# A change to a kernel

A Trainium2 kernel in Tile. Each change is traced through the code before it is run; then its result is given, and at the end why.

## The inputs

From the reference program:

~~~python
kernel_name = 'mk_prb_d1_jaxref_r4_515a58'
~~~

The reference program's inputs, by name, type and shape:

~~~text
L0_attn_hidden_states: float32 [1, 2048, 512]
L0_attn_w_qkv: float32 [1536, 512]
L0_attn_w_o: float32 [512, 512]
L0_ffn_gate_W_packed: int32 [4096, 256]
L0_ffn_gate_scales: float32 [4096, 16]
L0_ffn_up_W_packed: int32 [4096, 256]
L0_ffn_up_scales: float32 [4096, 16]
L0_ffn_down_W_packed: int32 [512, 2048]
L0_ffn_down_scales: float32 [512, 128]
~~~

## The kernel

This version passes the check below.

~~~python
import math
from contextlib import ExitStack
import concourse.bass as bass
import concourse.tile as tile
from concourse import mybir
from concourse._compat import with_exitstack
from concourse.masks import make_causal_mask, make_identity
F16 = mybir.dt.float16
BF16 = mybir.dt.bfloat16
F32 = mybir.dt.float32
F32R = mybir.dt.float32r
I32 = mybir.dt.int32
AF = mybir.ActivationFunctionType
ALU = mybir.AluOpType
AX = mybir.AxisListType
PSUM = bass.MemoryType.PSUM
P = 128
S = 2048
H = 512
HEADS = 16
D = H // HEADS
NT = S // P
TB = 512
NTB = S // TB
NK = H // P
NOG = H // P
NP = HEADS // 2
FF = 4096
GN = 512
NG = FF // GN
NC = GN // P
EPS = 1e-5
MASKED = -3.0e38
GELU_A = math.sqrt(0.044715)
GELU_B = 0.7978845608028654
SPLIT = 2.0**-12
HIGH = 0xFFFFF000 - (1 << 32)
HIGH_SCALE = (1.0 + SPLIT) / 4.0
MIXED_SCALE = -0.25 / SPLIT
STEPS = NTB * (NTB + 1) * 2
@with_exitstack
def block_kernel(
    ctx: ExitStack,
    tc: tile.TileContext,
    x: bass.AP,
    w_qk: bass.AP,
    w_v: bass.AP,
    w_o: bass.AP,
    packed: bass.AP,
    scales: bass.AP,
    out: bass.AP,
):
    nc = tc.nc
    const = ctx.enter_context(tc.tile_pool(name="const", bufs=1))
    ident = const.tile([P, P], F32, tag="ident", name="ident")
    make_identity(nc, ident)
    mask_qk = const.tile([P, TB], F32, tag="mask_qk", name="mask_qk")
    nc.vector.memset(mask_qk[:, : TB - P], 0.0)
    make_causal_mask(nc, mask_qk[:, TB - P :], mask_val=MASKED)
    ident_h = const.tile([P, P], BF16, tag="ident_h", name="ident_h")
    nc.vector.tensor_copy(ident_h, ident)
    ones_h = const.tile([P, P], BF16, tag="ones_h", name="ones_h")
    nc.vector.memset(ones_h, 1.0)
    ones = const.tile([P, D], F32, tag="ones", name="ones")
    nc.vector.memset(ones, 1.0)
    late = ctx.enter_context(tc.tile_pool(name="late", bufs=1, side="right"))
    aT = [
        [late.tile([P, TB], F32, tag=f"aT{og}_{b}", name=f"aT{og}_{b}") for b in range(NTB)]
        for og in range(NOG)
    ]
    norm_stack = ExitStack()
    norm = norm_stack.enter_context(tc.tile_pool(name="norm", bufs=1, side="right"))
    xnT = [norm.tile([P, NK, TB], F32, tag=f"xnT{b}", name=f"xnT{b}") for b in range(NTB)]
    with (
        tc.manual_schedule(),
        tc.tile_pool(name="small", bufs=4) as small,
        tc.tile_pool(name="wa", bufs=2) as wa,
        tc.tile_pool(name="vals", bufs=1) as vals,
        tc.tile_pool(name="qk", bufs=8) as qkp,
        tc.tile_pool(name="tops", bufs=4) as topsp,
        tc.tile_pool(name="neg", bufs=6) as negp,
        tc.tile_pool(name="probs", bufs=4) as probs,
        tc.tile_pool(name="sums", bufs=5) as sump,
        tc.tile_pool(name="clip", bufs=2) as clipp,
        tc.tile_pool(name="ps_s", bufs=3, space=PSUM) as ps_s,
        tc.tile_pool(name="ps_t", bufs=3, space=PSUM) as ps_t,
        tc.tile_pool(name="ps_m", bufs=1, space=PSUM) as ps_m,
    ):
        turn = [0]
        def spare(dtype, name):
            i = (turn[0] + 1) % 2
            return ps_m.tile([P, TB], dtype, tag=f"m{i}", name=name)
        v = [vals.tile([P, 4, H], F32, tag=f"v{b}", name=f"v{b}") for b in range(NTB)]
        parts = [vals.tile([P, 4, P], BF16, tag=f"parts{i}", name=f"parts{i}") for i in range(4)]
        for i in range(4):
            nc.gpsimd.memset(parts[i], 0.0)
        def load_qk(og):
            w = wa.tile([P, NK, 2, P], F32, tag="wqk", name=f"wqk{og}")
            nc.sync.dma_start(out=w, in_=w_qk[og].rearrange("p (k a o) -> p k a o", k=NK, a=2))
            return w
        qT, kT = {}, {}
        def project(og, b, which):
            w = wqk[og]
            ps = spare(F32, f"ps_qk{og}_{b}_{which}")
            for k in range(NK):
                nc.tensor.matmul(
                    ps,
                    lhsT=w[:, k, which, :],
                    rhs=xnT[b][:, k, :],
                    start=(k == 0),
                    stop=(k == NK - 1),
                )
            t = qkp.tile([P, TB], F32, tag=f"qk{which}", name=f"qk{which}_{og}_{b}")
            (qT, kT)[which][og, b] = t
            if which == 0:
                nc.scalar.activation(t, ps, AF.Copy, scale=1.0 / math.sqrt(D))
            else:
                nc.scalar.copy(t, ps)
        items = [(p, qb) for p in range(NP) for qb in range(NTB)]
        units = []
        for p, qb in items:
            units += [(p, qb, i, c) for i in range(4) for c in range(qb)]
            units += [(p, qb, i, qb) for i in reversed(range(4))]
        steps = [(p, qb, kt) for p, qb in items for kt in range(4 * qb + 4)]
        left = {(p, qb): 4 * (qb + 1) for p, qb in items}
        tops, negs = {}, {}
        def rows_of(p, h):
            j = 2 * (p % 2) + h
            return slice(D * j, D * (j + 1))
        def score_rows(n):
            p, qb, i, c = units[n]
            w = TB if c < qb else (i + 1) * P
            tiles = []
            for h in range(2):
                rows = rows_of(p, h)
                ps = ps_s.tile([P, TB], F32, tag="s", name=f"ps_s{n}_{h}")
                nc.tensor.matmul(
                    ps[:, :w],
                    lhsT=qT[p // 2, qb][rows, i * P : (i + 1) * P],
                    rhs=kT[p // 2, c][rows, :w],
                    start=True,
                    stop=True,
                )
                tiles.append(ps)
            return tiles
        def maxima(n, tiles):
            p, qb, i, c = units[n]
            if (p, qb) not in tops:
                tops[p, qb] = topsp.tile([P, 4, 2, NTB], F32, tag="tops", name=f"tops{p}_{qb}")
            w = TB if c < qb else (i + 1) * P
            for h, ps in enumerate(tiles):
                top = tops[p, qb][:, i, h, c : c + 1]
                if c == qb:
                    nc.vector.tensor_tensor_reduce(
                        ps[:, :w], ps[:, :w], mask_qk[:, TB - w :], 1.0, MASKED,
                        ALU.add, ALU.max, top,
                    )
                else:
                    nc.vector.tensor_reduce(top, ps[:, :w], AX.X, ALU.max)
            left[p, qb] -= 1
            if left[p, qb] == 0:
                split(n, p, qb)
        due = []
        def split(n, p, qb):
            negm = negp.tile([P, 4, 2], F32, tag="negm", name=f"negm{p}_{qb}")
            nc.vector.tensor_reduce(
                negm, tops[p, qb][:, :, :, : qb + 1], AX.X, ALU.max, negate=True
            )
            buf = parts[2 * (p % 2) + len(negs) % 2]
            part = buf.rearrange("p i (h w) -> p i h w", h=4)[:, :, 2 * (p % 2) : 2 * (p % 2) + 2]
            copy = buf.rearrange("p i (h w) -> p i h w", h=4)[:, :, :2] if p == NP - 1 else None
            for j in range(3):
                nc.gpsimd.tensor_copy(part[:, :, :, j], negm)
                if copy is not None:
                    nc.gpsimd.tensor_copy(copy[:, :, :, j], part[:, :, :, j])
                if j < 2:
                    nc.gpsimd.tensor_tensor(negm, negm, part[:, :, :, j], ALU.subtract)
            due.append((n + 3, p, qb, buf))
        def rows_from_parts():
            _, p, qb, buf = due.pop(0)
            pt = spare(BF16, f"pm{p}_{qb}")
            for i in range(4):
                nc.tensor.transpose(pt[:, i * P : (i + 1) * P], buf[:, i, :], ident_h)
            negs[p, qb] = negp.tile([P, TB], BF16, tag="neg", name=f"neg{p}_{qb}")
            nc.scalar.copy(negs[p, qb], pt)
        def copy_last():
            for b in range(NTB):
                for t, src in ((qT, qT[NOG - 1, b]), (kT, kT[NOG - 1, b])):
                    which = "01"[t is kT]
                    t[NOG, b] = qkp.tile([P, TB], F32, tag=f"qk{which}", name=f"qk{which}c{b}")
                    nc.sync.dma_start(out=t[NOG, b][:64], in_=src[64:])
        def score_cols(n, other=False):
            p, qb, kt = steps[n]
            c0 = max(0, kt - 4 * qb) * P
            tiles = []
            pool = ps_s if other else ps_t
            for h in range(2):
                first = rows_of(0 if other else p, h).start
                rows = slice(first, first + 3)
                ps = pool.tile([P, TB], F32, tag="s" if other else "t", name=f"ps_t{n}_{h}")
                nc.tensor.matmul(
                    ps[:, c0:],
                    lhsT=ones_h[rows, :],
                    rhs=negs[p, qb][rows, c0:],
                    start=True,
                    stop=False,
                )
                tiles.append(ps)
            return tiles
        def add_scores(n, tiles, other=False):
            p, qb, kt = steps[n]
            c0 = max(0, kt - 4 * qb) * P
            og = NOG if other else p // 2
            for h, ps in enumerate(tiles):
                rows = rows_of(0 if other else p, h)
                nc.tensor.matmul(
                    ps[:, c0:],
                    lhsT=kT[og, kt // 4][rows, (kt % 4) * P : (kt % 4 + 1) * P],
                    rhs=qT[og, qb][rows, c0:],
                    start=False,
                    stop=True,
                )
        def exponentials(n, tiles):
            p, qb, kt = steps[n]
            c0 = max(0, kt - 4 * qb) * P
            prob = probs.tile([P, 2, TB], F32, tag="prob", name=f"prob{n}")
            if kt < 4 * qb:
                for h, ps in enumerate(tiles):
                    nc.scalar.activation(prob[:, h, :], ps, AF.Exp)
                return prob
            clip = clipp.tile([P, 2, P], F32, tag="clip", name=f"clip{n}")
            for h, ps in enumerate(tiles):
                nc.scalar.activation(clip[:, h], ps[:, c0 : c0 + P], AF.Relu, scale=-1.0)
                if c0 + P < TB:
                    nc.scalar.activation(prob[:, h, c0 + P :], ps[:, c0 + P :], AF.Exp)
            diag = prob[:, :, c0 : c0 + P]
            nc.scalar.activation(diag, clip, AF.Exp, scale=-1.0)
            nc.gpsimd.affine_select(
                out=diag,
                in_=diag,
                compare_op=ALU.is_ge,
                fill=0.0,
                base=0,
                pattern=[[0, 2], [1, P]],
                channel_multiplier=-1,
            )
            return prob
        avs, sums = {}, {}
        def attend(n, prob):
            p, qb, kt = steps[n]
            if kt == 0:
                turn[0] = (NTB * p + qb) % 2
                avs[p, qb] = ps_m.tile([P, TB], F32, tag=f"m{turn[0]}", name=f"av{p}_{qb}")
            av = avs[p, qb]
            c0 = max(0, kt - 4 * qb) * P
            for h in range(4):
                head = 2 * p + h % 2
                nc.tensor.matmul(
                    av[D * h : D * (h + 1), c0:],
                    lhsT=v[kt // 4][:, kt % 4, D * head : D * (head + 1)] if h < 2 else ones,
                    rhs=prob[:, h % 2, c0:],
                    start=(kt == 0),
                    stop=(kt == 4 * qb + 3),
                )
            if kt == 4 * qb + 3:
                full.append((p, qb))
        full, invert = [], []
        def keep_attention():
            p, qb = full.pop(0)
            av = avs[p, qb]
            og, half = p // 2, slice(64 * (p % 2), 64 * (p % 2 + 1))
            if p % 2 == 0:
                sums[og, qb] = sump.tile([P, TB], F32, tag="sums", name=f"sums{og}_{qb}")
            nc.scalar.copy(aT[og][qb][half], av[:64])
            nc.vector.tensor_copy(sums[og, qb][half], av[64:])
            if p % 2 == 1:
                invert.extend((og, qb, i) for i in range(4))
        def normalize_attention():
            og, qb, i = invert.pop(0)
            part = sums[og, qb][:, i * P : (i + 1) * P]
            nc.vector.reciprocal(part, part)
            dst = aT[og][qb][:, i * P : (i + 1) * P]
            nc.gpsimd.tensor_tensor(dst, dst, part, ALU.mult)
        wqk = {0: None}
        with (
            tc.tile_pool(name="x", bufs=1) as xp,
            tc.tile_pool(name="xn", bufs=2) as xnp,
        ):
            xs = []
            for t in range(NT):
                xt = xp.tile([P, H], F32, tag=f"x{t % 8}", name=f"x{t}")
                nc.sync.dma_start(out=xt, in_=x[t * P : (t + 1) * P, :])
                xs.append(xt)
                if t == 3:
                    wqk[0] = load_qk(0)
                    wv = xp.tile([P, NK, H], F32, tag="wv", name="wv")
                    nc.sync.dma_start(out=wv, in_=w_v.rearrange("p (k o) -> p k o", k=NK))
            wqk[1] = load_qk(1)
            mvs, rstds = {}, {}
            def statistics(b):
                mv = small.tile([P, 4, 2], F32, tag="mv", name=f"mv{b}")
                for i in range(4):
                    st = small.tile([P, 6], F32, tag="st", name=f"st{b}_{i}")
                    nc.vector.bn_stats(st, xs[4 * b + i])
                    nc.vector.bn_aggr(mv[:, i, :], st)
                ve = small.tile([P, 4], F32, tag="ve", name=f"ve{b}")
                nc.vector.tensor_scalar(ve, mv[:, :, 1], EPS, None, ALU.add)
                sd = small.tile([P, 4], F32, tag="sd", name=f"sd{b}")
                nc.scalar.activation(sd, ve, AF.Sqrt)
                q = small.tile([P, 4], F32, tag="q", name=f"q{b}")
                nc.vector.reciprocal(q, sd)
                nc.vector.tensor_tensor(q, q, ve, ALU.mult)
                nc.vector.tensor_tensor(q, q, sd, ALU.add)
                nc.vector.tensor_scalar(q, q, 0.5, None, ALU.mult)
                rstd = small.tile([P, 4], F32, tag="rstd", name=f"rstd{b}")
                nc.vector.reciprocal(rstd, q)
                mvs[b], rstds[b] = mv, rstd
            def normalize(b, i):
                xn = xnp.tile([P, NK, 8, 16], F32, tag="xn", name=f"xn{b}_{i}")
                nc.vector.tensor_scalar(
                    xn,
                    xs[4 * b + i].rearrange("p (b r k) -> p k r b", b=16, r=8),
                    mvs[b][:, i, 0:1],
                    rstds[b][:, i : i + 1],
                    ALU.subtract,
                    ALU.mult,
                )
                pt = ps_t.tile([P, TB], F32, tag="t", name=f"ptx{b}_{i}")
                for k in range(NK):
                    nc.tensor.transpose(
                        pt[:, k * P : (k + 1) * P], xn[:, k].rearrange("p r b -> p (r b)"), ident
                    )
                nc.scalar.copy(
                    xnT[b][:, :, i * P : (i + 1) * P],
                    pt.rearrange("p (k t) -> p k t", k=NK),
                )
            def project_values(t):
                ps = ps_m.tile([P, H], F32, tag="m0", name=f"ps_v{t}")
                for k in range(NK):
                    nc.tensor.matmul(
                        ps,
                        lhsT=xnT[t // 4][:, k, (t % 4) * P : (t % 4 + 1) * P],
                        rhs=wv[:, k, :],
                        start=(k == 0),
                        stop=(k == NK - 1),
                    )
                nc.scalar.copy(v[t // 4][:, t % 4, :], ps)
            statistics(0)
            for i in range(4):
                normalize(0, i)
            done = 0
            for b in range(NTB):
                if b + 1 < NTB:
                    statistics(b + 1)
                project(0, b, 0)
                if b + 1 < NTB:
                    normalize(b + 1, 0)
                project(0, b, 1)
                for i in range(4):
                    if i > 0 and b + 1 < NTB:
                        normalize(b + 1, i)
                    for n in range(done, done + b + 1):
                        if due and n >= due[0][0]:
                            rows_from_parts()
                        ps = score_rows(n)
                        if n == done:
                            project_values(4 * b + i)
                        maxima(n, ps)
                    done += b + 1
        pending, waiting = [], False
        last = len(steps) - STEPS
        for n, (p, qb, kt) in enumerate(steps[:last]):
            og, own = p // 2, n % (2 * STEPS)
            if due and n + STEPS >= due[0][0]:
                rows_from_parts()
            ps = score_cols(n)
            ps_max = score_rows(n + STEPS)
            add_scores(n, ps)
            if len(pending) == 2:
                attend(*pending.pop(0))
            prob = exponentials(n, ps)
            maxima(n + STEPS, ps_max)
            if waiting:
                keep_attention()
            waiting = bool(full)
            pending.append((n, prob))
            if invert and kt < 4 * qb:
                normalize_attention()
            if og + 1 < NOG and own % 4 == 0 and 4 <= own <= 32:
                project(og + 1, own // 8 if own % 8 else own // 8 - 1, (own // 4) % 2)
            if own == 36 and og + 2 < NOG:
                wqk[og + 2] = load_qk(og + 2)
            if n == last - STEPS:
                copy_last()
        while due:
            rows_from_parts()
        for n in range(last, len(steps), 2):
            two = [score_cols(n), score_cols(n + 1, other=True)]
            add_scores(n, two[0])
            add_scores(n + 1, two[1], other=True)
            for _ in range(2):
                attend(*pending.pop(0))
            for i in range(2):
                pending.append((n + i, exponentials(n + i, two[i])))
            if waiting:
                keep_attention()
            waiting = bool(full)
            if invert:
                normalize_attention()
        while pending:
            attend(*pending.pop(0))
        while full:
            keep_attention()
        while invert:
            normalize_attention()
    lmp = ctx.enter_context(tc.tile_pool(name="lm", bufs=1, reuse_waits="tile"))
    accp = ctx.enter_context(tc.tile_pool(name="acc", bufs=1, reuse_waits="tile"))
    wdp = ctx.enter_context(tc.tile_pool(name="wd", bufs=2, reuse_waits="tile"))
    stage = ctx.enter_context(tc.tile_pool(name="stage", bufs=3, reuse_waits="tile"))
    tp = ctx.enter_context(tc.tile_pool(name="deq", bufs=2, reuse_waits="tile"))
    gup = ctx.enter_context(tc.tile_pool(name="gu", bufs=4, reuse_waits="tile"))
    ps_f = ctx.enter_context(tc.tile_pool(name="ps_f", bufs=8, space=PSUM))
    def bank(name):
        return ps_f.tile([P, TB], F32, tag="f", name=name)
    W = 2 * P
    def load_words(g, m, j):
        words = packed[g].rearrange("p (m c n) -> p m c n", m=3, c=2)[:, m]
        scale = scales[g].rearrange("b (m n) -> b m n", m=3)[:, m]
        pk = stage.tile([P, W], I32, tag="pk", name=f"pk{g}_{m}_{j}")
        if m < 2:
            cols = slice(j * P, (j + 1) * P)
            nc.sync.dma_start(out=pk.rearrange("p (c n) -> p c n", c=2), in_=words[:, :, cols])
        else:
            cols = slice((j % 2) * W, (j % 2 + 1) * W)
            nc.sync.dma_start(out=pk, in_=words[:, j // 2, cols])
        n = cols.stop - cols.start
        sc = stage.tile([P, W], F32, tag="sc", name=f"sc{g}_{m}_{j}")
        for r in range(8):
            nc.sync.dma_start(out=sc[16 * r : 16 * (r + 1), :n], in_=scale[:, cols])
        return pk, sc
    gu, wd = {}, {}
    def piece(g, m, j, staged):
        key = f"{g}_{m}_{j}"
        pk, sc = staged
        code = tp.tile([P, W], I32, tag="code", name=f"code{key}")
        nc.vector.tensor_scalar(code, pk, 0xFF, None, ALU.bitwise_and)
        yield 0.29
        spread = tp.tile([P, W], I32, tag="spread", name=f"spread{key}")
        nc.vector.scalar_tensor_tensor(
            spread, code, 12, code, ALU.logical_shift_left, ALU.bitwise_or
        )
        yield 0.43
        y = tp.tile([P, W], I32, tag="code", name=f"y{key}")
        nc.vector.tensor_scalar(
            y, spread, 9, 0x0E000E00, ALU.logical_shift_left, ALU.bitwise_and
        )
        yield 0.29
        nc.vector.tensor_scalar(y, y, 0x40004000, None, ALU.bitwise_or)
        yield 0.29
        nc.vector.tensor_scalar(
            spread, spread, 12, 0x80008000 - (1 << 32), ALU.logical_shift_left, ALU.bitwise_and
        )
        yield 0.29
        y16 = y.bitcast(F16)
        mag = tp.tile([P, W], I32, tag="mag", name=f"mag{key}")
        mag16 = mag.bitcast(F16)
        nc.vector.tensor_scalar(mag16, y16, 4.0, -4.0, ALU.min, ALU.add)
        yield 0.29
        nc.vector.tensor_tensor(mag16, mag16, y16, ALU.add)
        yield 0.43
        nc.vector.tensor_tensor(mag, mag, spread, ALU.bitwise_or)
        if m == 2:
            cols = slice((j % 2) * W, (j % 2 + 1) * W)
            for nib in range(2):
                c = 2 * (j // 2) + nib
                if (g, c) not in wd:
                    wd[g, c] = wdp.tile([P, H], F32, tag=f"wd{nib}", name=f"wd{g}_{c}")
                codes = mag16.rearrange("p (n nib) -> p nib n", nib=2)[:, nib]
                nc.gpsimd.tensor_tensor(wd[g, c][:, cols], codes, sc, ALU.mult)
            yield 0.43
            return
        w = tp.tile([P, NK, P], F32, tag="w", name=f"w{key}")
        for c in range(2):
            nc.gpsimd.tensor_tensor(
                w[:, 2 * c : 2 * c + 2],
                mag16.rearrange("p (c n nib) -> p c nib n", c=2, nib=2)[:, c],
                sc[:, :P].unsqueeze(1).to_broadcast([P, 2, P]),
                ALU.mult,
            )
        yield 0.43
        yield None
        parts = gup.tile([P, 3, NK, P], F32R, tag="gu", name=f"gu{key}")
        high = tp.tile([P, NK, P], F32, tag="high", name=f"high{key}")
        nc.vector.tensor_scalar(high.bitcast(I32), w.bitcast(I32), HIGH, None, ALU.bitwise_and)
        nc.gpsimd.tensor_tensor(parts[:, 1], w, high, ALU.subtract)
        nc.scalar.activation(parts[:, 2], high, AF.Copy, scale=SPLIT)
        nc.scalar.copy(parts[:, 0], high)
        nc.gpsimd.tensor_tensor(
            parts[:, 2], parts[:, 2].bitcast(F32), parts[:, 1].bitcast(F32), ALU.subtract
        )
        gu[g, m, j] = parts
        yield 0.43
    pieces = [(0, 0, 0), (0, 1, 0), (0, 2, 0)]
    for g in range(NG):
        for j in range(0, NC, 2):
            pieces += [(g, 0, j + 1), (g, 1, j + 1), (g, 2, j + 1)]
            h, i = (g, j + 2) if j + 2 < NC else (g + 1, 0)
            if h < NG:
                pieces += [(h, 0, i), (h, 1, i), (h, 2, i)]
    staged = []
    def fetch():
        if pieces:
            staged.append((pieces[0], load_words(*pieces.pop(0))))
    def weights():
        rest, made = None, 0
        while True:
            if made < limit[0]:
                key, words = staged.pop(0)
                ops = piece(*key, words)
                for i, cost in enumerate(ops):
                    if cost is None:
                        break
                    yield cost
                    if i == 3 and rest is not None:
                        yield from rest
                        rest = None
                fetch()
                made += 1
                if key[1] < 2:
                    rest = ops
            else:
                if rest is not None:
                    yield from rest
                    rest = None
                yield None
    work = weights()
    budget, limit = [0.0], [3]
    def advance(us):
        budget[0] = min(budget[0] + us, us + 0.3)
        while budget[0] > 0:
            cost = next(work)
            if cost is None:
                return
            budget[0] -= cost
    def need(made):
        while not made():
            assert next(work) is not None
    lm = [lmp.tile([P, 2, NK, TB], F32R, tag=f"lm{b}", name=f"lm{b}") for b in range(NTB)]
    xh = {}
    def end(rest):
        if rest is not None:
            for _ in rest:
                pass
    def token_rest(b, k):
        x, low, mixed = xnT[b][:, k], lm[b][:, 0, k], lm[b][:, 1, k]
        high = tp.tile([P, TB], F32, tag="high", name=f"highx{b}_{k}")
        nc.vector.tensor_scalar(high.bitcast(I32), x.bitcast(I32), HIGH, None, ALU.bitwise_and)
        nc.gpsimd.tensor_tensor(low, x, high, ALU.subtract)
        yield
        nc.vector.scalar_tensor_tensor(
            mixed, high, SPLIT, low.bitcast(F32), ALU.mult, ALU.subtract
        )
        nc.scalar.activation(low, low.bitcast(F32), AF.Copy, scale=1.0 / SPLIT)
    def token_high(b, k):
        xh[b, k] = late.tile([P, TB], F32R, tag=f"aT{k}_{b}", name=f"xh{b}_{k}")
        nc.vector.scalar_tensor_tensor(
            xh[b, k], lm[b][:, 0, k].bitcast(F32), -SPLIT, xnT[b][:, k], ALU.mult, ALU.add
        )
    with tc.manual_schedule():
        wo = []
        for og in range(0, NOG, 2):
            t = gup.tile([P, 3, NK, P], F32, tag="gu", name=f"wo{og}")
            for i in range(2):
                wo.append(t[:, i].rearrange("p k o -> p (k o)"))
                nc.sync.dma_start(out=wo[og + i], in_=w_o[og + i])
        acc = [accp.tile([P, H], F32, tag=f"acc{t}", name=f"acc{t}") for t in range(NT)]
        for t in range(NT):
            nc.sync.dma_start(out=acc[t], in_=x[t * P : (t + 1) * P, :])
            if t in (1, 2, 3):
                fetch()
        tokens = None
        for t in range(NT):
            po = bank(f"po{t}")
            for og in range(NOG):
                nc.tensor.matmul(
                    po,
                    lhsT=aT[og][t // 4][:, (t % 4) * P : (t % 4 + 1) * P],
                    rhs=wo[og],
                    start=(og == 0),
                    stop=(og == NOG - 1),
                )
            nc.vector.tensor_tensor(acc[t], acc[t], po, ALU.add)
            end(tokens)
            tokens = token_rest(t // 4, t % 4)
            next(tokens)
            if t >= 4:
                token_high(t // 4 - 1, t % 4)
            if t >= 3:
                advance(0.9)
        need(lambda: (0, 0, 0) in gu and (0, 1, 0) in gu)
        end(tokens)
        for k in range(NK):
            token_high(NTB - 1, k)
        norm_stack.close()
        ip = ctx.enter_context(
            tc.tile_pool(name="inter", bufs=10, side="right", reuse_waits="tile")
        )
        ep = ctx.enter_context(tc.tile_pool(name="elem", bufs=2, side="right", reuse_waits="tile"))
        def combine(ps, dst, name):
            t = ep.tile([P, TB], F32, tag="t", name=f"t{name}")
            nc.scalar.activation(t, ps[0], AF.Copy, scale=HIGH_SCALE)
            nc.vector.scalar_tensor_tensor(dst, ps[1], MIXED_SCALE, t, ALU.mult, ALU.add)
        def products(g, m, j, b):
            ps = [bank(f"gu{g}_{m}_{j}_{b}_{i}") for i in range(2)]
            parts = gu[g, m, j]
            for k in range(NK):
                for dst, i, mov, start, stop in (
                    (ps[0], 0, xh[b, k], k == 0, False),
                    (ps[0], 1, lm[b][:, 0, k], False, k == NK - 1),
                    (ps[1], 2, lm[b][:, 1, k], k == 0, k == NK - 1),
                ):
                    nc.tensor.matmul(dst, lhsT=parts[:, i, k], rhs=mov, start=start, stop=stop)
            return ps
        inters = {}
        def gate_and_up(g, j, b):
            name = f"{g}_{j}_{b}"
            need(lambda: (g, 0, j) in gu and (g, 1, j) in gu)
            ps = products(g, 0, j, b)
            down()
            gate = ep.tile([P, TB], F32, tag="gate", name=f"gate{name}")
            combine(ps, gate, f"g{name}")
            e = ep.tile([P, TB], F32, tag="e", name=f"e{name}")
            nc.scalar.activation(e, gate, AF.Square, scale=GELU_A)
            advance(0.5)
            nc.vector.scalar_tensor_tensor(e, e, 1.0, gate, ALU.add, ALU.mult)
            nc.scalar.activation(e, e, AF.Tanh, scale=GELU_B)
            add()
            ps = products(g, 1, j, b)
            down()
            nc.vector.scalar_tensor_tensor(gate, e, 1.0, gate, ALU.add, ALU.mult)
            advance(0.8)
            inter = ip.tile([P, TB], F32, tag="inter", name=f"inter{name}")
            combine(ps, inter, f"u{name}")
            nc.vector.scalar_tensor_tensor(inter, gate, 0.5, inter, ALU.mult, ALU.mult)
            inters[g, j, b] = inter
            if j % 2 == 1:
                downs.extend((g, j, 4 * b + i) for i in range(4))
            add()
            advance(1.4)
        downs, adds = [], []
        def down():
            if not downs:
                return
            g, j, t = downs.pop(0)
            po = bank(f"pd{g}_{j}_{t}")
            for c in (j - 1, j):
                nc.tensor.matmul(
                    po,
                    lhsT=inters[g, c, t // 4][:, (t % 4) * P : (t % 4 + 1) * P],
                    rhs=wd[g, c],
                    start=(c == j - 1),
                    stop=(c == j),
                )
            adds.append((g, j, t, po))
        def add():
            if not adds:
                return
            g, j, t, po = adds.pop(0)
            nc.vector.scalar_tensor_tensor(acc[t], po, 0.25, acc[t], ALU.mult, ALU.add)
            if (g, j) == (NG - 1, NC - 1):
                nc.sync.dma_start(out=out[t * P : (t + 1) * P, :], in_=acc[t])
        for g in range(NG):
            for j in range(NC):
                for b in range(NTB):
                    limit[0] = min(3 * (NC * g + j + 2), 3 * NC * NG)
                    gate_and_up(g, j, b)
        while downs:
            down()
            add()
def _arranged(a):
    import numpy as np
    x = np.asarray(a["L0_attn_hidden_states"]).reshape(S, H)
    w = np.asarray(a["L0_attn_w_qkv"])
    w_qk = w[: 2 * H].reshape(2, NOG, P, 16, 8, 4)
    w_qk = w_qk.transpose(1, 4, 3, 5, 0, 2).reshape(NOG, P, NK * 2 * P)
    w_v = w[2 * H :].reshape(H, 16, 8, 4).transpose(2, 1, 3, 0).reshape(P, NK * H)
    w_o = np.asarray(a["L0_attn_w_o"]).T.reshape(NOG, P, H)
    def wide(w):
        w = np.asarray(w).reshape(NG, 16, 8, 4, 16, 8, 2)
        return w.transpose(0, 5, 4, 6, 3, 2, 1).reshape(NG, P, 2 * GN)
    def wide_scales(s):
        return np.asarray(s).reshape(NG, 16, 8, 4, 16).transpose(0, 4, 3, 2, 1).reshape(NG, 16, GN)
    wd = np.asarray(a["L0_ffn_down_W_packed"]).reshape(H, NG, 16, 8, 2)
    wd = wd.transpose(1, 3, 2, 4, 0).reshape(NG, P, 2 * H)
    sd = np.asarray(a["L0_ffn_down_scales"]).reshape(H, NG, 16).transpose(1, 2, 0)
    packed = np.concatenate(
        [wide(a["L0_ffn_gate_W_packed"]), wide(a["L0_ffn_up_W_packed"]), wd], axis=2
    )
    scales = np.concatenate(
        [wide_scales(a["L0_ffn_gate_scales"]), wide_scales(a["L0_ffn_up_scales"]), sd], axis=2
    )
    named = {
        "x": x, "w_qk": w_qk, "w_v": w_v, "w_o": w_o, "packed": packed, "scales": scales
    }
    return {n: np.ascontiguousarray(v) for n, v in named.items()}
def kernel(**inputs):
    import concourse.bacc as bacc
    from concourse.bass_utils import run_bass_kernel_spmd
    arrays = _arranged(inputs)
    nc = bacc.Bacc("TRN2", target_bir_lowering=False, num_devices=1, dynamic_dma_scratch_size=1024)
    args = [
        nc.dram_tensor(n, v.shape, mybir.dt.from_np(v.dtype), kind="ExternalInput").ap()
        for n, v in arrays.items()
    ]
    out = nc.dram_tensor("out", (S, H), F32, kind="ExternalOutput").ap()
    with tile.TileContext(nc) as tc:
        block_kernel(tc, *args, out)
    r = run_bass_kernel_spmd(nc, [arrays], core_ids=[0])
    return r.results[0]["out"].reshape(1, S, H)
~~~

## The check

Each version is built for the chip and then run in the instruction-level simulator with its race detector on. The run must end, and the outputs must be finite and agree with the reference within bounds. A version can fail by a data race, a semaphore race, a deadlock, NaN or inf, wrong values, a read of memory that it has not written, or a refusal by the build. The simulator fills memory that was never written with NaN and refuses most reads of bytes that still belong to an earlier tile. Tile gives a tile its slot at its first write; tiles of one tag take their slots in the order in which the code first writes them, while other ready work may be reordered; a deadlock over slots is found when the kernel is built.

## Change 1, to the kernel above

~~~diff
--- before.py
+++ after.py
@@ -76,9 +76,9 @@
         tc.tile_pool(name="small", bufs=4) as small,
         tc.tile_pool(name="wa", bufs=2) as wa,
         tc.tile_pool(name="vals", bufs=1) as vals,
-        tc.tile_pool(name="qk", bufs=8) as qkp,
-        tc.tile_pool(name="tops", bufs=4) as topsp,
-        tc.tile_pool(name="neg", bufs=6) as negp,
+        tc.tile_pool(name="qk", bufs=9) as qkp,
+        tc.tile_pool(name="tops", bufs=6) as topsp,
+        tc.tile_pool(name="neg", bufs=8) as negp,
         tc.tile_pool(name="probs", bufs=4) as probs,
         tc.tile_pool(name="sums", bufs=5) as sump,
         tc.tile_pool(name="clip", bufs=2) as clipp,
@@ -100,6 +100,9 @@
             return w
         qT, kT = {}, {}
         def project(og, b, which):
+            for _ in project_halves(og, b, which):
+                pass
+        def project_halves(og, b, which):
             w = wqk[og]
             ps = spare(F32, f"ps_qk{og}_{b}_{which}")
             for k in range(NK):
@@ -110,30 +113,34 @@
                     start=(k == 0),
                     stop=(k == NK - 1),
                 )
+                if k == 1:
+                    yield
             t = qkp.tile([P, TB], F32, tag=f"qk{which}", name=f"qk{which}_{og}_{b}")
             (qT, kT)[which][og, b] = t
             if which == 0:
                 nc.scalar.activation(t, ps, AF.Copy, scale=1.0 / math.sqrt(D))
             else:
                 nc.scalar.copy(t, ps)
-        items = [(p, qb) for p in range(NP) for qb in range(NTB)]
-        units = []
-        for p, qb in items:
-            units += [(p, qb, i, c) for i in range(4) for c in range(qb)]
-            units += [(p, qb, i, qb) for i in reversed(range(4))]
-        steps = [(p, qb, kt) for p, qb in items for kt in range(4 * qb + 4)]
-        left = {(p, qb): 4 * (qb + 1) for p, qb in items}
+            yield
+        units, steps = [], []
+        for qb in range(NTB):
+            units += [(qb, i, c) for i in range(4) for c in range(qb)]
+            units += [(qb, i, qb) for i in reversed(range(4))]
+            steps += [(qb, kt) for kt in range(4 * qb + 4)]
+        left = {(p, qb): 4 * (qb + 1) for p in range(NP) for qb in range(NTB)}
         tops, negs = {}, {}
         def rows_of(p, h):
             j = 2 * (p % 2) + h
             return slice(D * j, D * (j + 1))
-        def score_rows(n):
-            p, qb, i, c = units[n]
+        def tile_of(pool, name):
+            return pool.tile([P, TB], F32, tag="s" if pool is ps_s else "t", name=name)
+        def score_rows(p, n, pool):
+            qb, i, c = units[n]
             w = TB if c < qb else (i + 1) * P
             tiles = []
             for h in range(2):
                 rows = rows_of(p, h)
-                ps = ps_s.tile([P, TB], F32, tag="s", name=f"ps_s{n}_{h}")
+                ps = tile_of(pool, f"ps_s{p}_{n}_{h}")
                 nc.tensor.matmul(
                     ps[:, :w],
                     lhsT=qT[p // 2, qb][rows, i * P : (i + 1) * P],
@@ -143,8 +150,8 @@
                 )
                 tiles.append(ps)
             return tiles
-        def maxima(n, tiles):
-            p, qb, i, c = units[n]
+        def maxima(p, n, tiles):
+            qb, i, c = units[n]
             if (p, qb) not in tops:
                 tops[p, qb] = topsp.tile([P, 4, 2, NTB], F32, tag="tops", name=f"tops{p}_{qb}")
             w = TB if c < qb else (i + 1) * P
@@ -159,76 +166,71 @@
                     nc.vector.tensor_reduce(top, ps[:, :w], AX.X, ALU.max)
             left[p, qb] -= 1
             if left[p, qb] == 0:
-                split(n, p, qb)
-        due = []
-        def split(n, p, qb):
+                split(p, qb)
+        due, tick = [], [0]
+        def split(p, qb):
             negm = negp.tile([P, 4, 2], F32, tag="negm", name=f"negm{p}_{qb}")
             nc.vector.tensor_reduce(
                 negm, tops[p, qb][:, :, :, : qb + 1], AX.X, ALU.max, negate=True
             )
-            buf = parts[2 * (p % 2) + len(negs) % 2]
+            buf = parts[2 * (p % 2) + qb % 2]
             part = buf.rearrange("p i (h w) -> p i h w", h=4)[:, :, 2 * (p % 2) : 2 * (p % 2) + 2]
-            copy = buf.rearrange("p i (h w) -> p i h w", h=4)[:, :, :2] if p == NP - 1 else None
             for j in range(3):
                 nc.gpsimd.tensor_copy(part[:, :, :, j], negm)
-                if copy is not None:
-                    nc.gpsimd.tensor_copy(copy[:, :, :, j], part[:, :, :, j])
                 if j < 2:
                     nc.gpsimd.tensor_tensor(negm, negm, part[:, :, :, j], ALU.subtract)
-            due.append((n + 3, p, qb, buf))
+            due.append((tick[0] + 3, p, qb, buf))
         def rows_from_parts():
             _, p, qb, buf = due.pop(0)
+            og, half = p // 2, slice(64 * (p % 2), 64 * (p % 2 + 1))
             pt = spare(BF16, f"pm{p}_{qb}")
             for i in range(4):
                 nc.tensor.transpose(pt[:, i * P : (i + 1) * P], buf[:, i, :], ident_h)
-            negs[p, qb] = negp.tile([P, TB], BF16, tag="neg", name=f"neg{p}_{qb}")
-            nc.scalar.copy(negs[p, qb], pt)
-        def copy_last():
-            for b in range(NTB):
-                for t, src in ((qT, qT[NOG - 1, b]), (kT, kT[NOG - 1, b])):
-                    which = "01"[t is kT]
-                    t[NOG, b] = qkp.tile([P, TB], F32, tag=f"qk{which}", name=f"qk{which}c{b}")
-                    nc.sync.dma_start(out=t[NOG, b][:64], in_=src[64:])
-        def score_cols(n, other=False):
-            p, qb, kt = steps[n]
+            if (og, qb) not in negs:
+                negs[og, qb] = negp.tile([P, TB], BF16, tag="neg", name=f"neg{og}_{qb}")
+            nc.scalar.copy(negs[og, qb][half], pt[half])
+        def rows_when_due():
+            if due and tick[0] >= due[0][0]:
+                rows_from_parts()
+            tick[0] += 1
+        def score_cols(p, n, pool):
+            qb, kt = steps[n]
             c0 = max(0, kt - 4 * qb) * P
             tiles = []
-            pool = ps_s if other else ps_t
             for h in range(2):
-                first = rows_of(0 if other else p, h).start
+                first = rows_of(p, h).start
                 rows = slice(first, first + 3)
-                ps = pool.tile([P, TB], F32, tag="s" if other else "t", name=f"ps_t{n}_{h}")
+                ps = tile_of(pool, f"ps_t{p}_{n}_{h}")
                 nc.tensor.matmul(
                     ps[:, c0:],
                     lhsT=ones_h[rows, :],
-                    rhs=negs[p, qb][rows, c0:],
+                    rhs=negs[p // 2, qb][rows, c0:],
                     start=True,
                     stop=False,
                 )
                 tiles.append(ps)
             return tiles
-        def add_scores(n, tiles, other=False):
-            p, qb, kt = steps[n]
+        def add_scores(p, n, tiles):
+            qb, kt = steps[n]
             c0 = max(0, kt - 4 * qb) * P
-            og = NOG if other else p // 2
             for h, ps in enumerate(tiles):
-                rows = rows_of(0 if other else p, h)
+                rows = rows_of(p, h)
                 nc.tensor.matmul(
                     ps[:, c0:],
-                    lhsT=kT[og, kt // 4][rows, (kt % 4) * P : (kt % 4 + 1) * P],
-                    rhs=qT[og, qb][rows, c0:],
+                    lhsT=kT[p // 2, kt // 4][rows, (kt % 4) * P : (kt % 4 + 1) * P],
+                    rhs=qT[p // 2, qb][rows, c0:],
                     start=False,
                     stop=True,
                 )
-        def exponentials(n, tiles):
-            p, qb, kt = steps[n]
+        def exponentials(p, n, tiles):
+            qb, kt = steps[n]
             c0 = max(0, kt - 4 * qb) * P
-            prob = probs.tile([P, 2, TB], F32, tag="prob", name=f"prob{n}")
+            prob = probs.tile([P, 2, TB], F32, tag="prob", name=f"prob{p}_{n}")
             if kt < 4 * qb:
                 for h, ps in enumerate(tiles):
                     nc.scalar.activation(prob[:, h, :], ps, AF.Exp)
                 return prob
-            clip = clipp.tile([P, 2, P], F32, tag="clip", name=f"clip{n}")
+            clip = clipp.tile([P, 2, P], F32, tag="clip", name=f"clip{p}_{n}")
             for h, ps in enumerate(tiles):
                 nc.scalar.activation(clip[:, h], ps[:, c0 : c0 + P], AF.Relu, scale=-1.0)
                 if c0 + P < TB:
@@ -246,10 +248,10 @@
             )
             return prob
         avs, sums = {}, {}
-        def attend(n, prob):
-            p, qb, kt = steps[n]
+        def attend(p, n, prob):
+            qb, kt = steps[n]
             if kt == 0:
-                turn[0] = (NTB * p + qb) % 2
+                turn[0] = (NTB * p + qb) % 2 if p < NP - 2 else p % 2
                 avs[p, qb] = ps_m.tile([P, TB], F32, tag=f"m{turn[0]}", name=f"av{p}_{qb}")
             av = avs[p, qb]
             c0 = max(0, kt - 4 * qb) * P
@@ -315,6 +317,7 @@
                 rstd = small.tile([P, 4], F32, tag="rstd", name=f"rstd{b}")
                 nc.vector.reciprocal(rstd, q)
                 mvs[b], rstds[b] = mv, rstd
+            xns = {}
             def normalize(b, i):
                 xn = xnp.tile([P, NK, 8, 16], F32, tag="xn", name=f"xn{b}_{i}")
                 nc.vector.tensor_scalar(
@@ -325,7 +328,10 @@
                     ALU.subtract,
                     ALU.mult,
                 )
-                pt = ps_t.tile([P, TB], F32, tag="t", name=f"ptx{b}_{i}")
+                xns[b, i] = xn
+            def flip(b, i):
+                pt = ps_m.tile([P, TB], F32, tag=f"m{i % 2 if b == 0 else 0}", name=f"ptx{b}_{i}")
+                xn = xns.pop((b, i))
                 for k in range(NK):
                     nc.tensor.transpose(
                         pt[:, k * P : (k + 1) * P], xn[:, k].rearrange("p r b -> p (r b)"), ident
@@ -334,7 +340,7 @@
                     xnT[b][:, :, i * P : (i + 1) * P],
                     pt.rearrange("p (k t) -> p k t", k=NK),
                 )
-            def project_values(t):
+            def value_halves(t):
                 ps = ps_m.tile([P, H], F32, tag="m0", name=f"ps_v{t}")
                 for k in range(NK):
                     nc.tensor.matmul(
@@ -344,67 +350,77 @@
                         start=(k == 0),
                         stop=(k == NK - 1),
                     )
+                    if k == 1:
+                        yield
                 nc.scalar.copy(v[t // 4][:, t % 4, :], ps)
+                yield
             statistics(0)
             for i in range(4):
                 normalize(0, i)
-            done = 0
+                flip(0, i)
+            later = [(1, b, which) for b in range(NTB) for which in range(2)]
+            n = 0
             for b in range(NTB):
                 if b + 1 < NTB:
                     statistics(b + 1)
+                    normalize(b + 1, 0)
                 project(0, b, 0)
-                if b + 1 < NTB:
-                    normalize(b + 1, 0)
                 project(0, b, 1)
                 for i in range(4):
-                    if i > 0 and b + 1 < NTB:
-                        normalize(b + 1, i)
-                    for n in range(done, done + b + 1):
-                        if due and n >= due[0][0]:
-                            rows_from_parts()
-                        ps = score_rows(n)
-                        if n == done:
-                            project_values(4 * b + i)
-                        maxima(n, ps)
-                    done += b + 1
+                    if b + 1 < NTB:
+                        flip(b + 1, i)
+                    full_width = [value_halves(4 * b + i)] * 2
+                    if b >= 2:
+                        full_width += [project_halves(*later.pop(0))] * 2
+                    for j in range(b + 1):
+                        rows_when_due()
+                        tiles = [score_rows(0, n, ps_s), score_rows(1, n, ps_t)]
+                        for p in range(2):
+                            maxima(p, n, tiles[p])
+                        if j == 0 and i < 3 and b + 1 < NTB:
+                            normalize(b + 1, i + 1)
+                        n += 1
+                        for _ in range(-(-len(full_width) // (b + 1 - j))):
+                            next(full_width.pop(0))
         pending, waiting = [], False
-        last = len(steps) - STEPS
-        for n, (p, qb, kt) in enumerate(steps[:last]):
-            og, own = p // 2, n % (2 * STEPS)
-            if due and n + STEPS >= due[0][0]:
-                rows_from_parts()
-            ps = score_cols(n)
-            ps_max = score_rows(n + STEPS)
-            add_scores(n, ps)
+        for m in range((NP - 2) * STEPS):
+            p, n = divmod(m, STEPS)
+            ahead = p + 3 if p % 2 == 0 else p + 1
+            og, own = p // 2, m % (2 * STEPS)
+            rows_when_due()
+            ps = score_cols(p, n, ps_t)
+            ps_max = score_rows(ahead, n, ps_s)
+            add_scores(p, n, ps)
             if len(pending) == 2:
                 attend(*pending.pop(0))
-            prob = exponentials(n, ps)
-            maxima(n + STEPS, ps_max)
+            prob = exponentials(p, n, ps)
+            maxima(ahead, n, ps_max)
             if waiting:
                 keep_attention()
             waiting = bool(full)
-            pending.append((n, prob))
+            pending.append((p, n, prob))
+            qb, kt = steps[n]
             if invert and kt < 4 * qb:
                 normalize_attention()
-            if og + 1 < NOG and own % 4 == 0 and 4 <= own <= 32:
-                project(og + 1, own // 8 if own % 8 else own // 8 - 1, (own // 4) % 2)
-            if own == 36 and og + 2 < NOG:
+            if og > 0 and og + 1 < NOG and own in (1, 2, 6, 8, 16, 18):
+                i = (1, 2, 6, 8, 16, 18).index(own)
+                project(og + 1, i // 2 + 1, i % 2)
+            if og + 2 < NOG and own in (76, 78):
+                project(og + 2, 0, (own - 76) // 2)
+            if og + 2 < NOG and own == 20:
                 wqk[og + 2] = load_qk(og + 2)
-            if n == last - STEPS:
-                copy_last()
         while due:
             rows_from_parts()
-        for n in range(last, len(steps), 2):
-            two = [score_cols(n), score_cols(n + 1, other=True)]
-            add_scores(n, two[0])
-            add_scores(n + 1, two[1], other=True)
+        for n in range(STEPS):
+            two = [score_cols(NP - 2, n, ps_t), score_cols(NP - 1, n, ps_s)]
+            for i in range(2):
+                add_scores(NP - 2 + i, n, two[i])
             for _ in range(2):
                 attend(*pending.pop(0))
             for i in range(2):
-                pending.append((n + i, exponentials(n + i, two[i])))
-            if waiting:
+                pending.append((NP - 2 + i, n, exponentials(NP - 2 + i, n, two[i])))
+            while full:
                 keep_attention()
-            waiting = bool(full)
             if invert:
                 normalize_attention()
         while pending:
~~~

### Trace

1. The diff, in order.
 - Pools: `qk` 8→9, `tops` 4→6, `neg` 6→8.
 - `project` now drains `project_halves`, a generator that yields after k=1 and after the copy. It uses `spare` (PSUM tags m0/m1, one buffer each).
 - `units` and `steps` lose p: 40 entries each. `score_rows` and `score_cols` take a pool. `split` uses `tick`. `negs` is keyed by og and filled one half at a time. `copy_last` is gone.
 - `attend` sets `turn` to `p % 2` for p ≥ 6.
 - `flip` moves the input transposes from ps_t to m0/m1. `value_halves` splits the V projection on m0.
 - The first phase scores pairs 0 and 1 and interleaves halves through `full_width`.
 - The main loop scores `ahead`, with new projection points. The last loop runs pairs 6 and 7 together.

2. Space. Is SBUF exceeded? The growth is 4 KiB (two qk tags) + 256 B (tops) + 2 KiB (neg) + 64 B (negm). In KiB, the first phase is: const 3.1, late 32, norm 32, small 0.75, wa 8, vals 36, qk 36, tops 0.75, neg 8.25, probs 16, sums 10, clip 2, x and wv 24, xn 4, or about 212.9. The unchanged second part holds const 3.1, late 32, norm 32, lm 64, acc 32, wd 8, stage 6, deq 14, gu 24, or about 215.1, and the passing version builds it. The limit therefore lies above 212.9. PSUM remains 3+3+2 = 8 banks. Space closes.

3. Are the projections ready for `ahead`? The values for p=0..5 are 3, 2, 5, 4, 7, 6, so each of pairs 2..7 is scored once. In the first phase `later` holds 8 entries, and b=2 and b=3 pop four each, so og 1 is complete. At m=76 and 78, og 2 b=0 is made. In p=2, unit n=4 needs b=1 (made at own 1, 2), n=12 needs b=2 (6, 8), n=24 needs b=3 (16, 18). Each is earlier. og 3 follows the same pattern one group later.

4. Slots of qk. Tiles 0–7 are og 0 and og 1; tile 8 is og 2 b=0. Tile 9 takes slot 0 at m=81. qT[0,0] is last read at m=43 and kT[0,0] by m=67, both before it. Tile 12 takes a slot of og 0, too. `wqk[2]` at m=20 reuses the slot of `wqk[0]`, whose projections are finished. This closes.

5. `negs` halves. Pair 3 writes rows 64–127 of `negs[1, qb]` during p=0, pair 2 rows 0–63 during p=1. `score_cols(2, n, ...)` reads rows 0–2 and 32–34. The last pair-2 entry is due three ticks into p=2 and is read at n=24. Eight buffers hold two groups, and og 2 starts only in p=2, when og 0 has been consumed. `parts` columns not filled are the zeros of the memset. This closes.

6. The last loop. Pair 6 uses m0 and pair 7 uses m1. Before it `turn` is 1 (p=5, qb=3), and `while due` uses m0. In the first trip two `attend` calls finish pair 5, and `while full` evacuates it before the next trip writes m0 and m1. At qb=0, 1 and 2, both accumulators are kept in the trip that completes them; those of qb=3 are kept after the loop. This closes.

7. m0 in the first phase. `value_halves` stays open from its first half to its second. b=1 spreads them over j=0 and j=1. Does `flip` take m0 between? In the `b` loop `flip` runs only at the head of an i, after `full_width` is empty. This closes.

8. m1 in the first phase. `turn[0]` is still 0, so `spare` always returns m1. It serves both `project_halves` and `rows_from_parts`, with one buffer. Can a `pt` be asked for while a projection is half done? The schedule of halves for b=2 with four entries is ceil(4/3)=2 after j=0, ceil(2/2)=1 after j=1, 1 after j=2, so a projection is open across the call of `rows_when_due` at j=2. For b=3 the counts are 1, 1, 1, 1: value, value, projection half after j=2, projection half after j=3. It is open across the call at j=3.

9. Ticks. `rows_when_due` checks and then increments, so at unit n the check sees tick = n, and `split` later in that unit sees n+1, giving a due time of n+4.
 - qb=0 ends at n=3: due 7, popped at n=7 and n=8, in b=1, where no projection is open.
 - qb=1 ends at n=11: due 15, popped at n=15 and n=16. In b=2, n=12+3i+j, so these are i=1 with j=0 and j=1, both before the first projection half. Safe.
 - qb=2 ends at n=23: due 27, popped at n=27 and n=28. In b=3, n=24+4i+j, so n=27 is i=0, j=3.

10. At n=27, then, `next(full_width.pop(0))` after j=2 has already issued `project_halves(1, 2, 0)` for k=0 and k=1 into its m1 tile. `rows_when_due` now calls `rows_from_parts`, whose `pt = spare(BF16, ...)` needs m1, and whose first write is a `nc.tensor.transpose`. The slot is released only after all accessors of the projection's tile, among them matmuls k=2 and k=3 and the scalar copy. The two matmuls are written after j=3, later on the same tensor queue, inside `tc.manual_schedule()`.

11. Could the later matmuls go first? The tensor queue runs matmuls in program order; the Trainium skill states that only weight loads are pulled ahead. Under the manual schedule the transpose precedes k=2 in that order. The transpose awaits a release that depends on instructions behind it, a cycle that no timing breaks. Only a scheduler that reorders despite the manual schedule would escape, and its lines are not printed.

12. Weighing. Slots, halves, readiness and the last loop close. The m1 cycle at n=27 arises from fixed Python counts and involves one buffer, so it is met on every schedule that keeps the written order. The forecast is a deadlock over the m1 slot, found when the kernel is built.

Verdict before the run: it deadlocks (chance of passing: 9 in 100).

### Result

The version deadlocked.

~~~text
DeadlockException: Deadlock detected!
Tile wqk3_3595 (needed by I-3596, InstDMACopy from kernel.py::99) is waiting for a slot of tag 'wqk' of pool 'wa' (bufs=2); all of that tag's slots are held by wqk1_193, wqk2_1697.
Tile pm0_2_984 (needed by I-985, InstMatmult from kernel.py::188) is waiting for a slot of tag 'm1' of pool 'ps_m' (bufs=1); all of that tag's slots are held by ps_qk1_2_0_981.
If the tiles on a line above must be live at the same time, raise bufs= for their tag or give some of them another tag.
  line 732, in kernel: with tile.TileContext(nc) as tc:
~~~

## Trying a fix

Step 10 found this: `pm0_2` waits at n=27 for `m1`, held by the half-done `ps_qk1_2_0`. The `wqk3` line follows, since `wqk1` still awaits that projection. While both use `m1`, no projection may straddle a due pop; putting its halves first in `full_width` supplies this without extra PSUM.

~~~diff
--- before.py
+++ after.py
@@ -372,5 +372,5 @@
                     full_width = [value_halves(4 * b + i)] * 2
                     if b >= 2:
-                        full_width += [project_halves(*later.pop(0))] * 2
+                        full_width = [project_halves(*later.pop(0))] * 2 + full_width
                     for j in range(b + 1):
                         rows_when_due()
~~~

For b=2 both projection halves now follow j=0; for b=3 they follow j=0 and j=1, so `m1` is open only at the call of j=1. The pops fall at n=15, 16, 27 and 28, thus j=0, 1, 3 and 0: none meets it. The value halves stay open later, but on `m0`, and finish before the next `flip`. Space is unchanged. A fault hidden later in the rewritten loops is the main risk. Chance of passing: 85 in 100.

The patched version passed the check.

The run confirms that the new order builds and agrees with the reference in the simulator; the patched version was not run on a chip. It cures the deadlock by the written order alone. At b=2 both projection halves now follow j=0, so the value halves are spread in their place. Safety still rests on counts: `rows_when_due` does not test whether a projection is half done, and changed counts could bring the cycle back.

## Why change 1 failed

The rule comes from the code and message: a one-buffer tag cannot serve a tile whose first write comes before one of the holder's accesses in the fixed order of one engine's queue. Before the change `project` issued its four matmuls and its copy in one call, so no other `spare` tile could fall between them.

On a chip. The build stops while the instructions are being ordered, so no program exists and nothing reaches a chip.

The trace in hindsight. Steps 8 to 10 decided it, and their counts hold: the halves stay open across j=3, and the entry falls due there. Step 11 left open whether the scheduler might reorder past the manual order, resting on lines not printed; the message settles that it did not escape. The `wqk3` wait was not foreseen, since step 4 treated `wqk[2]` alone, but it follows from the same stall. The patched version shows no second fault and supports the closures of space, slots, halves and the last loop.

To carry over. When a change splits a PSUM accumulation into a generator resumed between other calls, list every tile of the same one-buffer tag that can be first written between its halves, running the counters to the exact trip.
